# A change to a kernel

A Trainium2 kernel in Tile. Each change is traced through the code before it is run; then its result is given, and at the end why.

## The inputs

From the reference program:

~~~python
kernel_name = 'mk_seq_postln_d2_jaxref_r4_9bc4da'
~~~

The reference program's inputs, by name, type and shape:

~~~text
L0_attn_data: float32 [4, 1024, 1024]
L0_attn_weight: float32 [1024, 1024]
L0_attn_mask: int32 [1024, 1024]
L0_ffn_weight: float32 [1024, 1024]
L0_ffn_bias: float32 [1024]
L0_ffn_lora_A: float32 [3, 16, 1024]
L0_ffn_lora_B: float32 [3, 1024, 16]
L0_ffn_lora_start_indices: int32 [4]
L1_attn_Win: float32 [128, 1024]
L1_attn_bin: float32 [128]
L1_attn_ln1_w: float32 [4, 128]
L1_attn_ln1_b: float32 [4, 128]
L1_attn_phz_re: float32 [4, 128]
L1_attn_phz_im: float32 [4, 128]
L1_attn_lc_re: float32 [4, 128]
L1_attn_lc_im: float32 [4, 128]
L1_attn_sc_lin: float32 [4, 128]
L1_attn_ln2_w: float32 [4, 128]
L1_attn_ln2_b: float32 [4, 128]
L1_attn_W1: float32 [4, 512, 128]
L1_attn_b1: float32 [4, 512]
L1_attn_W2: float32 [4, 128, 512]
L1_attn_b2: float32 [4, 128]
L1_attn_lnl_w: float32 [128]
L1_attn_lnl_b: float32 [128]
L1_attn_Wout: float32 [1024, 128]
L1_attn_bout: float32 [1024]
L1_ffn_W: float32 [1024, 1024]
L1_ffn_b: float32 [1024]
L1_ffn_A: float32 [8, 16, 1024]
L1_ffn_B: float32 [8, 1024, 16]
L1_ffn_router_W: float32 [8, 1024]
L1_ffn_router_b: float32 [8]
~~~

## The kernel

This version passes the check below.

~~~python
from contextlib import ExitStack
from functools import partial
import concourse.bass as bass
import concourse.tile as tile
from concourse import mybir
from concourse._compat import with_exitstack
from concourse.bass import ds
from concourse.masks import make_identity
F32 = mybir.dt.float32
I32 = mybir.dt.int32
AF = mybir.ActivationFunctionType
ALU = mybir.AluOpType
AX = mybir.AxisListType
PSUM = bass.MemoryType.PSUM
P = 128
NB = 4
S = 1024
D = 1024
NT = NB * S // P
TB = S // P
KC = D // P
HF = 512
BLK = 32
N_LORA, R0 = 3, 16
N_EXP, R1 = 8, 16
LORA_SCALE0 = 1.0
LORA_SCALE1 = 2.0
Q_START, Q_STOP = 179, S - 1
DEPTH, DIM, DFF = 4, 128, 512
FC = DFF // P
EPS = 1e-5
U = 512
NU = NB * S // U
HU = U // 2
LAYER = 13
_NAMES = ["ln1_w", "ln1_b", "phz_re", "phz_im", "lc_re", "lc_im", "sc_lin", "ln2_w", "ln2_b", "b2"]
COL = {n: i * DEPTH for i, n in enumerate(_NAMES)}
COL["b1"] = len(_NAMES) * DEPTH
COL["bin"] = COL["b1"] + DEPTH * FC
COL["lnl_w"] = COL["bin"] + 1
COL["lnl_b"] = COL["bin"] + 2
NCOL = COL["bin"] + 3
@with_exitstack
def block_kernel(
    ctx: ExitStack,
    tc: tile.TileContext,
    x_d: bass.AP,
    xT_d: bass.AP,
    w0_d: bass.AP,
    mask_d: bass.AP,
    w1_d: bass.AP,
    bias1_d: bass.AP,
    a1_d: bass.AP,
    b1_d: bass.AP,
    start_d: bass.AP,
    win_d: bass.AP,
    par_d: bass.AP,
    mw1_d: bass.AP,
    mw2_d: bass.AP,
    wout_d: bass.AP,
    bout_d: bass.AP,
    w3_d: bass.AP,
    bias3_d: bass.AP,
    a3_d: bass.AP,
    b3_d: bass.AP,
    rw_d: bass.AP,
    rb_d: bass.AP,
    out_d: bass.AP,
):
    nc = tc.nc
    V, A, G, T = nc.vector, nc.scalar, nc.gpsimd, nc.tensor
    NR0 = N_LORA * R0
    NR1 = N_EXP * R1
    const = ctx.enter_context(tc.tile_pool(name="const", bufs=1))
    small = ctx.enter_context(tc.tile_pool(name="small", bufs=2))
    sb = ctx.enter_context(tc.tile_pool(name="sb", bufs=1))
    def dram(name, shape):
        return tc.dram_tile(shape, F32, name=name)
    a1_s = dram("a1_s", [KC, P, D])
    a3_s = dram("a3_s", [KC, P, D])
    a0q_s = dram("a0q_s", [7, 2, P, 4, HU])
    a1q_s = [dram(f"a1q{b}_s", [7, 2, P, 4, HU]) for b in range(NB)]
    a3q_s = [dram(f"a3q{b}_s", [7, P, 4, HF]) for b in range(NB)]
    lo_s = [dram(f"lo{i}_s", [P, D]) for i in range(4)]
    win_s = dram("win_s", [P, KC, DIM])
    wout_s = dram("wout_s", [P, D])
    bias3_s = dram("bias3_s", [1, D])
    mw_s = [dram(f"mw{l}_s", [P, 2 * DFF]) for l in range(DEPTH)]
    ct_s = [dram(f"ct{l}_s", [P, S]) for l in range(DEPTH)]
    sn_s = [dram(f"sn{l}_s", [P, S]) for l in range(DEPTH)]
    x2_s = [[dram(f"x2_{g}_{i}_s", [P, 2, 4, HU]) for i in range(2)] for g in range(NU)]
    x3_s = [dram(f"x3_{g}_s", [P, 2, 2, 2, 4, P]) for g in range(NU)]
    blocks = const.tile([P, P], F32, name="blocks")
    G.memset(blocks, 0.0)
    for i in range(P // BLK):
        G.memset(blocks[ds(i * BLK, BLK), ds(i * BLK, BLK)], 1.0)
    ident = const.tile([P, P], F32, name="ident")
    make_identity(nc, ident)
    ones = const.tile([P, P], F32, name="ones")
    G.memset(ones, 1.0)
    cen = const.tile([P, P], F32, name="cen")
    V.tensor_scalar(cen, ident, -1.0 / DIM, None, ALU.add)
    avg_d = const.tile([P, 32], F32, name="avg_d")
    G.memset(avg_d, 1.0 / D)
    avg_c = const.tile([P, 32], F32, name="avg_c")
    G.memset(avg_c, 1.0 / DIM)
    eps = const.tile([P, 1], F32, name="eps")
    G.memset(eps, EPS)
    par = const.tile([P, NCOL], F32, name="par")
    nc.sync.dma_start(par, par_d)
    def col(name, i=0):
        return par[:, COL[name] + i : COL[name] + i + 1]
    def cols(name, n=DEPTH):
        return par[:, COL[name] : COL[name] + n]
    rad = const.tile([P, DEPTH], F32, name="rad")
    g1i = const.tile([P, DEPTH], F32, name="g1i")
    g2i = const.tile([P, DEPTH], F32, name="g2i")
    b1c = const.tile([P, DEPTH * FC], F32, name="b1c")
    b2c = const.tile([P, DEPTH], F32, name="b2c")
    binc = const.tile([P, 1], F32, name="binc")
    bias1c = const.tile([P, KC], F32, name="bias1c")
    boutc = const.tile([P, KC], F32, name="boutc")
    csc = const.tile([P, DEPTH, P], F32, name="csc")
    sel = const.tile([P, NB], F32, name="sel")
    own = const.tile([P, N_EXP], F32, name="own")
    rw = const.tile([P, KC, N_EXP], F32, name="rw")
    rb = const.tile([P, N_EXP], F32, name="rb")
    def big(name, shape, tag, bufs):
        return sb.tile(shape, F32, name=name, tag=tag, bufs=bufs)
    def half_tile(name):
        return big(name, [P, U], "act", 8)
    def k8(name, shape):
        return big(name, shape, "k8", 8)
    def whole(name, shape):
        return big(name, shape, "whole", 2)
    def pair(name):
        return big(name, [P, 2, D], "pair", 2)
    def block(name, shape):
        return big(name, shape, "blk", 5)
    def c4(name):
        return big(name, [P, D], "c4", 3)
    stp = ctx.enter_context(tc.tile_pool(name="ps_st", bufs=1, space=PSUM))
    mmp = ctx.enter_context(tc.tile_pool(name="ps_mm", bufs=4, space=PSUM))
    pcp = ctx.enter_context(tc.tile_pool(name="ps_pc", bufs=2, space=PSUM))
    stats = stp.tile([P, 2, HU], F32, name="stats")
    def stat(tag, n):
        return stats[:, ("sd", "sc").index(tag), :n]
    accp = ctx.enter_context(tc.tile_pool(name="ps_acc", bufs=1, space=PSUM))
    def bank():
        return mmp.tile([P, U], F32, name="mm", tag="mm")
    def spot(name):
        return pcp.tile([P, U], F32, name=name, tag="pc")
    def centre_rows(w, n, out=None):
        out = w if out is None else out
        rs = small.tile([P, 1], F32, name="crow", tag="crow", bufs=4)
        k = w.shape[0]
        A.activation(w, w, AF.Identity, accum_out=rs[:k])
        V.tensor_scalar(rs[:k], rs[:k], 1.0 / n, None, ALU.mult)
        V.tensor_scalar(out, w, rs[:k], None, ALU.subtract)
    def rstd_rows(sums, n, avg, tag):
        seg = n // 4
        ps = stat(tag, S // 4)
        for j in range(4):
            T.matmul(
                ps[ds(32 * j, 32), :seg], lhsT=avg, rhs=sums[:, ds(j * seg, seg)],
                start=True, stop=True, tile_position=(0, 32 * j),
            )
        sd = small.tile([P, S // 4], F32, name="sd", tag=tag, bufs=1)
        A.activation(sd[:, :seg], ps[:, :seg], AF.Sqrt, bias=eps)
        V.reciprocal(sd[:, :seg], sd[:, :seg])
        return sd, seg
    def spread(dst, sd, seg):
        for j in range(4):
            G.partition_broadcast(
                dst[:, ds(j * seg, seg)], sd[32 * j : 32 * j + 1, :seg], channels=P
            )
    mark = [None]
    def prep_lora(a_d, b_d, ka, kb, n):
        at = c4("at_raw")
        a = at[:, : KC * n].rearrange("p (c n) -> p c n", n=n)
        nc.sync.dma_start(a, a_d)
        aT = c4("aT")
        for g in range(2):
            tp = spot("aTp")
            for c in range(4):
                T.transpose(tp[:n, ds(c * P, P)], a[:, 4 * g + c, :], ident)
            A.copy(aT[:n, ds(g * HF, HF)], tp[:n, :])
        G.dma_start(lo_s[ka][:n, :], aT[:n, :])
        b = c4("b_raw")
        nc.sync.dma_start(b[:n, :], b_d)
        centre_rows(b[:n, :], D)
        G.dma_start(lo_s[kb][:n, :], b[:n, :])
    prep_lora(a1_d, b1_d, 0, 1, NR0)
    starts = small.tile([P, 4], I32, name="starts", bufs=1)
    nc.sync.dma_start(starts, start_d.partition_broadcast(P))
    startf = small.tile([P, 4], F32, name="startf", bufs=1)
    V.tensor_copy(startf, starts)
    need = small.tile([P, 1], F32, name="need", bufs=1)
    G.memset(need, 2.0)
    for row, n in ((R0, 1), (2 * R0, 2), (64, 0), (64 + R0, 1), (64 + 2 * R0, 2)):
        G.affine_select(
            out=need, in_=need, compare_op=ALU.is_ge, fill=2.0 + n,
            base=row - 1, pattern=[[0, 1]], channel_multiplier=-1,
        )
    for b in range(NB):
        le = small.tile([P, 4], F32, name="le")
        V.tensor_scalar(le, startf, float(b), None, ALU.is_le)
        cnt = small.tile([P, 1], F32, name="cnt")
        V.tensor_reduce(cnt, le, AX.X, ALU.add)
        V.tensor_scalar(
            sel[:, b : b + 1], cnt, need, LORA_SCALE0, ALU.is_equal, ALU.mult
        )
    braw = small.tile([2 * KC, P], F32, name="braw", bufs=1)
    nc.sync.dma_start(braw[:KC, :], bias1_d.rearrange("o (c p) -> (o c) p", p=P))
    nc.sync.dma_start(braw[KC:, :], bout_d.rearrange("o (c p) -> (o c) p", p=P))
    btp = stat("sd", 2 * KC)
    T.transpose(btp, braw, ident[: 2 * KC, : 2 * KC])
    bcol = small.tile([P, 2 * KC], F32, name="bcol", bufs=1)
    V.tensor_copy(bcol, btp)
    def centre_cols(dst, src):
        tot = stat("sd", KC)
        T.matmul(tot, lhsT=ones, rhs=src, start=True, stop=True)
        m = small.tile([P, 1], F32, name="mcol")
        V.tensor_reduce(m, tot, AX.X, ALU.add)
        V.tensor_scalar(m, m, 1.0 / D, None, ALU.mult)
        V.tensor_scalar(dst, src, m, None, ALU.subtract)
    centre_cols(bias1c, bcol[:, :KC])
    SLOTS0 = (0, 5, 4, 1, 6, 2, 3)
    SLOTS1 = (0, 5, 4, 1, 3, 2, 6)
    def left_sums(lo, hi, out, e):
        s1, s2, s3, s4 = out
        e.tensor_tensor(s1, lo[1], hi[1], ALU.add)
        e.tensor_tensor(s2, s1, lo[0], ALU.subtract)
        e.tensor_tensor(s3, lo[0], lo[1], ALU.subtract)
        e.tensor_tensor(s4, hi[0], s2, ALU.subtract)
    def right_sums(lo, hi, out, e):
        t1, t2, t3, t4 = out
        e.tensor_tensor(t1, lo[1], lo[0], ALU.subtract)
        e.tensor_tensor(t2, hi[1], t1, ALU.subtract)
        e.tensor_tensor(t3, hi[1], lo[1], ALU.subtract)
        e.tensor_tensor(t4, hi[0], t2, ALU.subtract)
    def halves(w):
        return [w[:, ds(j * HF, HF)] for j in range(2)]
    def store_operands(q, c, w, s1, s2, s4, dma):
        def put_slot(k, t):
            if len(q.shape) == 5:
                dma(q[k, :, :, c, :].rearrange("o p n -> p o n"),
                    t.rearrange("p (o n) -> p o n", n=HU))
            else:
                dma(q[k, :, c, :], t)
        x, y = halves(w[:, 0, :]), halves(w[:, 1, :])
        for k, t in enumerate((x[0], x[1], y[0], y[1], s1, s2, s4)):
            put_slot(k, t)
    def x_tiles():
        return [k8("xT", [P, U // P, 4, P]) for _ in range(2)]
    xT = x_tiles()
    w0 = [None] * KC
    w0p = []
    first = [bank() for _ in range(4)] + [spot("mm") for _ in range(2)]
    def first_x(c):
        return xT[c // 4][:, :, c % 4, :]
    for n, c in enumerate((0, 4, 1, 5, 2, 6, 3, 7)):
        tag, bufs = (("blk", 5), ("h", 2), ("blk", 5), ("blk", 5))[n % 4]
        mk = sb.tile([P, D], I32, name="mk", tag=tag, bufs=bufs)
        nc.sync.dma_start(mk, mask_d[ds(c * P, P), :])
        if c < 4:
            w0p.append(k8("w0", [P, 2, D]))
        w = w0[c] = w0p[c % 4][:, c // 4, :]
        nc.sync.dma_start(w, w0_d[ds(c * P, P), :])
        nc.sync.dma_start(
            first_x(c), xT_d[ds(0, U // P), :, c, :].rearrange("t p n -> p t n")
        )
        rows = small.tile([P, D // BLK], F32, name="rows", tag="rows")
        V.tensor_reduce(rows, mk.rearrange("p (n j) -> p n j", j=BLK), AX.X, ALU.add)
        sums = stat(("sd", "sc")[n % 2], D // BLK)
        T.matmul(sums, lhsT=blocks, rhs=rows, start=True, stop=True)
        keep = small.tile([P, D // BLK, 1], F32, name="keep", tag="keep")
        V.tensor_scalar(keep.rearrange("p n j -> p (n j)"), sums, 0.0, None, ALU.is_gt)
        w3d = w.rearrange("p (n j) -> p n j", j=BLK)
        V.tensor_tensor(w3d, w3d, keep.to_broadcast([P, D // BLK, BLK]), ALU.mult)
        V.tensor_tensor(w[:, ds(c * P, P)], w[:, ds(c * P, P)], ident, ALU.add)
        centre_rows(w, D)
        for o in range(6):
            T.matmul(
                first[o].rearrange("p (t n) -> p t n", n=P), lhsT=w[:, ds(o * P, P)],
                rhs=first_x(c), start=(n == 0), stop=(n == KC - 1),
            )
    last_pe = [None]
    def in_turn(ins):
        if last_pe[0] is not None:
            tc.add_manual_dep(
                ins.ins, last_pe[0].ins.name,
                mybir.DependencyInfo(
                    mybir.DependencyClass.NoSync, mybir.DependencyReason.DATA
                ),
                reason="dense order",
            )
        last_pe[0] = ins
    def product(ps, lhs, rhs, n):
        for c in range(n):
            ins = T.matmul(ps, lhsT=lhs(c), rhs=rhs(c), start=(c == 0), stop=(c == n - 1))
            if c == 0:
                in_turn(ins)
        return ps
    plan = {}
    taken = {}
    clock = [12]
    def put(at, *pieces):
        plan.setdefault(at, []).extend(pieces)
    def put_in(lo, hi, pieces):
        n, most = len(pieces), 0
        while True:
            free = [k for k in range(lo, hi + 1) for _ in range(most + 1 - taken.get(k, 0))]
            if len(free) >= n:
                break
            most += 1
        for i, piece in enumerate(pieces):
            k = free[i * len(free) // n]
            taken[k] = taken.get(k, 0) + 1
            put(k, piece)
    def tick():
        for piece in plan.pop(clock[0], ()):
            piece()
        clock[0] += 1
    def square_in(z, bias, ssum, start):
        s3 = ssum.rearrange("p (t n) -> p t n", n=HU)
        kw = {} if bias is None else dict(bias=bias)
        if start:
            A.activation(s3, z, AF.Square, **kw)
        else:
            sq = big("sq", [P, U], "sq", 2)
            A.activation(sq.rearrange("p (t n) -> p t n", n=HU), z, AF.Square, **kw)
            V.tensor_tensor(ssum, ssum, sq, ALU.add)
    def norm_rows(ssum):
        rs = big("rs", [P, U], "rs", 2)
        sd, seg = rstd_rows(ssum, U, avg_d, "sd")
        spread(rs, sd, seg)
        return rs
    def z_tiles():
        return [k8("z1", [P, 2, 4, HU]) for _ in range(2)]
    def t_tiles(shape):
        return [k8("tt", [P, 2] + shape) for _ in range(2)]
    def moving(z, t):
        return (z[0][0], t[0][1], t[0][0], t[1][0], z[1][1], z[1][0], t[1][1])
    def t_out(t, cs=None):
        o = [t[0][:, 0], t[0][:, 1], t[1][:, 0], t[1][:, 1]]
        return o if cs is None else [a[:, cs, :] for a in o]
    def project(q, ops, z, after):
        for p in range(2):
            cs = ds(2 * p, 2)
            c11, c12 = z[0][:, 0, cs, :], z[0][:, 1, cs, :]
            c21, c22 = z[1][:, 0, cs, :], z[1][:, 1, cs, :]
            for i in range(7):
                w = block("wq", [P, 4, HU])
                nc.sync.dma_start(w, q[SLOTS0[i], p])
                ps = bank().rearrange("p (o n) -> p o n", n=HU)
                for o in range(2):
                    product(ps[:, o, :], lambda c: w[:, c, ds(o * P, P)], ops[i], 4)
                if i == 0:
                    A.copy(c11, ps)
                elif i == 1:
                    V.tensor_tensor(c21, ps, c11, ALU.add)
                elif i == 2:
                    V.tensor_tensor(c12, ps, c21, ALU.add)
                elif i == 3:
                    V.tensor_tensor(c22, ps, c12, ALU.add)
                    V.tensor_tensor(c21, ps, c21, ALU.add)
                elif i == 4:
                    V.tensor_tensor(c12, ps, c12, ALU.add)
                elif i == 5:
                    V.tensor_tensor(c11, ps, c11, ALU.add)
                    after(p, 0)
                else:
                    V.tensor_tensor(c21, ps, c21, ALU.add)
                    after(p, 1)
                tick()
    def load_x(g):
        x = x_tiles()
        for j in range(2):
            mark[0] = nc.sync.dma_start(
                x[j],
                xT_d[ds(g * (U // P), U // P), :, ds(4 * j, 4), :].rearrange("t p c n -> p t c n"),
            )
        quarter = [[x[j][:, ds(2 * h, 2)] for h in range(2)] for j in range(2)]
        t = t_tiles([2, 4, P])
        right_sums(quarter[0], quarter[1], t_out(t), G)
        return [
            (lambda a: lambda c: a[:, :, c, :])(a) for a in moving(quarter, [[k[:, 0], k[:, 1]] for k in t])
        ]
    def mixed(z, t):
        q = [[z[j][:, h] for h in range(2)] for j in range(2)]
        return [
            (lambda a: lambda c: a[:, c, :])(a) for a in moving(q, [[k[:, 0], k[:, 1]] for k in t])
        ]
    def stage0(ops):
        ssum, z, t = big("ssum", [P, U], "ssum", 2), z_tiles(), t_tiles([4, HU])
        def after(p, j):
            cs = ds(2 * p, 2)
            for c in range(2 * p, 2 * p + 2):
                square_in(z[j][:, :, c, :], None, ssum, p == 0 and j == 0 and c == 0)
            if j:
                right_sums(
                    [z[0][:, h, cs, :] for h in range(2)], [z[1][:, h, cs, :] for h in range(2)],
                    t_out(t, cs), (G, V)[p],
                )
        project(a0q_s, ops, z, after)
        return mixed(z, t), norm_rows(ssum)
    def finish_ln(z, ssum, bias):
        rs = norm_rows(ssum)
        for c in range(KC):
            r = rs if len(z[c].shape) == 2 else rs.rearrange("p (t n) -> p t n", n=HU)
            V.scalar_tensor_tensor(z[c], z[c], bias[:, c : c + 1], r, ALU.add, ALU.mult)
    def stage1(g, ops, rs, q):
        ssum = big("ssum", [P, U], "ssum", 2)
        z = [whole("z2", [P, 2, 4, HU]) for _ in range(2)]
        r4 = rs.rearrange("p (t o n) -> p t o n", o=1, n=HU).to_broadcast([P, 2, 2, HU])
        def after(p, j):
            y = z[j][:, :, ds(2 * p, 2), :]
            V.tensor_tensor(y, y, r4, ALU.mult)
            for c in range(2 * p, 2 * p + 2):
                k = 4 * j + c
                square_in(z[j][:, :, c, :], bias1c[:, k : k + 1], ssum, k == 0)
        project(q, ops, z, after)
        chunks = [z[c // 4][:, :, c % 4, :] for c in range(KC)]
        finish_ln(chunks, ssum, bias1c)
        for j in range(2):
            nc.sync.dma_start(x2_s[g][j], z[j])
        def into():
            if g % 2 == 0:
                hs[g // 2] = big("h", [P, S], "h", 2)
            win = c4("win")
            nc.sync.dma_start(win, win_s.rearrange("p c n -> p (c n)"))
            ps = spot("hp")
            product(
                ps.rearrange("p (t n) -> p t n", n=HU),
                lambda c: win[:, ds(c * DIM, DIM)], lambda c: chunks[c], KC,
            )
            A.activation(hs[g // 2][:, ds((g % 2) * U, U)], ps, AF.Identity, bias=binc)
        return into
    def leave(g):
        st, z = {}, []
        def piece(o):
            if o == 0:
                st["w"] = c4("wout")
                nc.sync.dma_start(st["w"], wout_s)
                st["sum"] = big("ssum", [P, U], "ssum", 2)
            y = half_tile("x3")
            nc.sync.dma_start(
                y.rearrange("p (t n) -> p t n", n=HU), x2_s[g][o // 4][:, :, o % 4, :]
            )
            ps = product(
                spot("mo"), lambda _: st["w"][:, ds(o * P, P)],
                lambda _: hs[g // 2][:, ds((g % 2) * U, U)], 1,
            )
            V.tensor_tensor(y, ps, y, ALU.add)
            square_in(
                y.rearrange("p (t n) -> p t n", n=HU), boutc[:, o : o + 1], st["sum"], o == 0
            )
            z.append(y)
            if o == KC - 1:
                done()
        def done():
            finish_ln(z, st["sum"], boutc)
            if g % 2 == 0:
                qs[g // 2] = small.tile([P, 2, KC], F32, name="qs", tag="qs")
            lo, hi = ((Q_START, U), (0, Q_STOP - U))[g % 2]
            for c in range(KC):
                for i in range(2):
                    nc.sync.dma_start(
                        x3_s[g][:, i, c // 4, :, c % 4, :],
                        z[c][:, ds(i * HU, HU)].rearrange("p (m n) -> p m n", n=P),
                    )
                junk = big("sq", [P, U], "sq", 2)
                A.activation(
                    junk[:, lo:hi], z[c][:, lo:hi], AF.Identity,
                    accum_out=qs[g // 2][:, g % 2, c : c + 1],
                )
        return [partial(piece, o) for o in range(KC)]
    def route(qs):
        q = small.tile([P, KC], F32, name="q", tag="q")
        V.tensor_tensor(q, qs[:, 0, :], qs[:, 1, :], ALU.add)
        V.tensor_scalar(q, q, 1.0 / (Q_STOP - Q_START), None, ALU.mult)
        lg = stat("sd", N_EXP)
        for c in range(KC):
            qr = small.tile([P, P], F32, name="qr", tag="qr")
            V.tensor_scalar(qr, ones, q[:, c : c + 1], None, ALU.mult)
            T.matmul(lg, lhsT=qr, rhs=rw[:, c, :], start=(c == 0), stop=(c == KC - 1))
        e = small.tile([P, N_EXP], F32, name="e", tag="e")
        V.tensor_tensor(e, lg, rb, ALU.add)
        mx = small.tile([P, 1], F32, name="mx", tag="mx")
        V.tensor_reduce(mx, e, AX.X, ALU.max)
        V.tensor_scalar(e, e, mx, None, ALU.subtract)
        A.activation(e, e, AF.Exp)
        tot = small.tile([P, 1], F32, name="tot", tag="tot")
        V.tensor_reduce(tot, e, AX.X, ALU.add)
        V.reciprocal(tot, tot)
        V.tensor_tensor(e, e, own, ALU.mult)
        mine = small.tile([P, 1], F32, name="mine", tag="mine")
        V.tensor_reduce(mine, e, AX.X, ALU.add)
        g = small.tile([P, 1], F32, name="gate", tag="gate")
        V.tensor_scalar(g, mine, tot, LORA_SCALE1, ALU.mult, ALU.mult)
        return g
    def stage3(g, wq, bias3):
        for i in range(2):
            x = [block("x3", [P, 2, 4, P]) for _ in range(2)]
            for j in range(2):
                nc.sync.dma_start(x[j], x3_s[g][:, i, j])
            s12, s4 = (block("s", [P, 2, 4, P]) for _ in range(2))
            left_sums(
                [x[0][:, m] for m in range(2)], [x[1][:, m] for m in range(2)],
                (s12[:, 0], s12[:, 1], x[0][:, 1], s4[:, 0]), G,
            )
            ops = (
                x[0][:, 0], s12[:, 1], s12[:, 0], x[0][:, 1], s4[:, 0], x[1][:, 0], x[1][:, 1]
            )
            z = whole("z4", [P, 2, D])
            (c11, c12), (c21, c22) = (halves(z[:, m, :]) for m in range(2))
            bl, br = halves(bias3)
            st = small.tile([P, 2, 2], F32, name="st4", tag="st4", bufs=4)
            def squares(m, n):
                sq = big("sq", [P, U], "sq", 2)
                A.activation(
                    sq, z[:, m, ds(n * HF, HF)], AF.Square, accum_out=st[:, m, n : n + 1]
                )
            for k in range(7):
                ps = product(bank(), lambda c: ops[k][:, c, :], lambda c: wq[k][:, c, :], 4)
                if k == 0:
                    V.tensor_tensor(c11, ps, bl, ALU.add)
                    V.tensor_tensor(c12, ps, br, ALU.add)
                elif k == 1:
                    V.tensor_tensor(c21, ps, c12, ALU.add)
                elif k == 2:
                    V.tensor_tensor(c12, ps, c21, ALU.add)
                    G.tensor_tensor(c21, c21, bl, ALU.add)
                    G.tensor_tensor(c21, c21, br, ALU.subtract)
                elif k == 3:
                    V.tensor_tensor(c22, ps, c12, ALU.add)
                    squares(1, 1)
                    V.tensor_tensor(c21, ps, c21, ALU.add)
                elif k == 4:
                    V.tensor_tensor(c12, ps, c12, ALU.add)
                    squares(0, 1)
                elif k == 5:
                    V.tensor_tensor(c11, ps, c11, ALU.add)
                    squares(0, 0)
                else:
                    V.tensor_tensor(c21, ps, c21, ALU.add)
                    squares(1, 0)
                tick()
            for m in range(2):
                r = small.tile([P, 1], F32, name="r4", tag="r4", bufs=4)
                V.tensor_scalar(st[:, m, 1:2], st[:, m, 1:2], 1.0 / D, EPS, ALU.mult, ALU.add)
                A.activation(r, st[:, m, 0:1], AF.Sqrt, bias=st[:, m, 1:2], scale=1.0 / D)
                V.reciprocal(r, r)
                V.tensor_scalar(z[:, m, :], z[:, m, :], r, None, ALU.mult)
                nc.sync.dma_start(out_d[ds(g * U + (2 * i + m) * P, P), :], z[:, m, :])
    def merge(w_of, ka, kb, n, gate, sums, q, dma):
        st = {}
        at = (0, 64) if n <= 64 else (0, 0)
        def start():
            st["a"], st["b"] = aT, b = c4("aT"), c4("b")
            for k in sorted(set(at)):
                nc.sync.dma_start(aT[ds(k, n), :], lo_s[ka][:n, :])
                nc.sync.dma_start(b[ds(k, n), :], lo_s[kb][:n, :])
                V.tensor_scalar(b[ds(k, n), :], b[ds(k, n), :], gate(k), None, ALU.mult)
        def add(c, i, js):
            if "a" not in st:
                start()
            if c not in st:
                st[c] = w_of(c)
            for j in js:
                k = at[j]
                ps = product(
                    spot("mg"), lambda _: st["a"][ds(k, n), ds((4 * i + c) * P, P)],
                    lambda _: st["b"][ds(k, n), ds(j * HF, HF)], 1,
                )
                w = st[c][:, i, ds(j * HF, HF)]
                V.tensor_tensor(w, w, ps, ALU.add)
            if i and 1 in js:
                w = st[c]
                s1, s2, s4 = (half_tile("s") for _ in range(3))
                x = halves(w[:, 0, :])
                sums(x, halves(w[:, 1, :]), (s1, s2, x[1], s4), V)
                store_operands(q, c, w, s1, s2, s4, dma)
        if n <= 64:
            return [partial(add, c, i, (0, 1)) for c in range(4) for i in range(2)]
        return [partial(add, c, i, (j,)) for c in range(4) for i in range(2) for j in range(2)]
    def reload(src, c):
        w = pair("w")
        for i in range(2):
            nc.sync.dma_start(w[:, i, :], src[4 * i + c])
        return w
    def channel_rs(h):
        sq = big("csq", [P, S], "t", 2)
        A.activation(sq, h, AF.Square)
        sd, seg = rstd_rows(sq, S, avg_c, "sc")
        rs = big("crs", [P, S], "t", 2)
        spread(rs, sd, seg)
        return rs
    def sequence(b, at):
        st = {}
        def first(l):
            st["ct"], st["sn"] = ct, sn = big("ct", [P, S], "ct", 1), big("sn", [P, S], "sn", 1)
            nc.sync.dma_start(ct, ct_s[l])
            nc.sync.dma_start(sn, sn_s[l])
            st["mw"] = big("mw", [P, 2 * DFF], "mw", 1)
            nc.sync.dma_start(st["mw"], mw_s[l])
            y = channel_rs(hs[b])
            V.tensor_tensor(y, hs[b], y, ALU.mult)
            A.activation(y, y, AF.Silu, bias=col("ln1_b", l), scale=col("ln1_w", l))
            st["u"] = u = big("u", [P, S], "t", 2)
            decay = rad[:, l : l + 1].to_broadcast([P, S])
            V.tensor_tensor(u, ct, y, ALU.mult)
            V.tensor_tensor_scan(u, decay, u, g1i[:, l : l + 1], ALU.mult, ALU.add)
            V.tensor_tensor(y, sn, y, ALU.mult)
            V.tensor_tensor_scan(y, decay, y, g2i[:, l : l + 1], ALU.mult, ALU.add)
            V.tensor_tensor(u, ct, u, ALU.mult)
            V.tensor_tensor(y, sn, y, ALU.mult)
            V.tensor_tensor(u, u, y, ALU.add)
        def convolved(l):
            for j in range(2):
                js = ds(j * HF, HF)
                cv = spot("cv")
                T.matmul(cv, lhsT=csc[:, l, :], rhs=st["u"][:, js], start=True, stop=True)
                V.tensor_tensor(hs[b][:, js], hs[b][:, js], cv, ALU.add)
        def second(l):
            st["y"] = y = channel_rs(hs[b])
            V.tensor_tensor(y, hs[b], y, ALU.mult)
        def forward(l, step):
            mw, items = st["mw"], range(2 * FC)
            for n in items[2 * step - 2 : 2 * step] if step else ():
                j, f = divmod(n, FC)
                if f == 0:
                    st["o"] = accp.tile([P, HF], F32, name="o2", tag="o2")
                T.matmul(
                    st["o"], lhsT=mw[:, ds(DFF + f * DIM, DIM)], rhs=st[n],
                    start=(f == 0), stop=(f == FC - 1),
                )
                if f == FC - 1:
                    hj = hs[b][:, ds(j * HF, HF)]
                    V.scalar_tensor_tensor(hj, st["o"], b2c[:, l : l + 1], hj, ALU.add, ALU.add)
            for n in items[2 * step : 2 * step + 2]:
                j, f = divmod(n, FC)
                a = spot("a_ps")
                T.matmul(
                    a, lhsT=mw[:, ds(f * P, P)], rhs=st["y"][:, ds(j * HF, HF)],
                    start=True, stop=True,
                )
                st[n] = s = big("a_sb", [P, HF], "a_sb", 4)
                A.activation(s, a, AF.Silu, bias=b1c[:, l * FC + f : l * FC + f + 1])
        def final():
            y = channel_rs(hs[b])
            V.tensor_tensor(hs[b], hs[b], y, ALU.mult)
        for l in range(DEPTH):
            base = int(at + LAYER * l)
            put(base, partial(first, l))
            put(base + 5, partial(convolved, l))
            put(base + 6, partial(second, l))
            for step in range(FC + 1):
                put(base + 8 + step, partial(forward, l, step))
            for k in (5, 8, 9, 10, 11, 12):
                taken[base + k] = taken.get(base + k, 0) + 1
        put(int(at + LAYER * DEPTH), final)
    hs, qs = {}, {}
    def adapt1(b, w_of=None, dma=nc.sync.dma_start):
        return merge(
            w_of or partial(reload, a1_s), 0, 1, NR0, lambda k: sel[ds(k, NR0), b : b + 1],
            left_sums, a1q_s[b], dma,
        )
    def adapt3(b):
        return merge(
            partial(reload, a3_s), 2, 3, NR1, lambda k: route(qs[b]),
            right_sums, a3q_s[b], nc.sync.dma_start,
        )
    def after_final(b):
        return 56 * (b + 1) + 5 + LAYER * DEPTH + 2
    for b in range(NB):
        sequence(b, 56 * (b + 1) + 5)
    for g in range(NU):
        at = 28 * g + 31
        taken[at] = taken.get(at, 0) + 1
    for b in range(NB):
        if b:
            put_in(56 * b - 12, 56 * b + 6, adapt1(b))
        at = after_final(b)
        put_in(at, at + (23, 15)[b == 3], leave(2 * b) + leave(2 * b + 1))
        put_in(*((at + 25, at + 41) if b < 3 else (299, 306)), adapt3(b))
    ssum0 = big("ssum", [P, U], "ssum", 2)
    z1, t1 = z_tiles(), t_tiles([4, HU])
    def evict0(o, ps):
        z = z1[o // 4][:, :, o % 4, :]
        A.copy(z, ps.rearrange("p (t n) -> p t n", n=HU))
        square_in(z, None, ssum0, o == 0)
    for o in range(6):
        evict0(o, first[o])
    def prep_weight(dst, src, c, tile_of):
        w = tile_of("w")
        for i in range(2):
            k, wi = 4 * i + c, w[:, i, :]
            mark[0] = nc.sync.dma_start(wi, src[ds(k * P, P), :])
            V.tensor_tensor(wi[:, ds(k * P, P)], wi[:, ds(k * P, P)], ident, ALU.add)
            centre_rows(wi, D)
            G.dma_start(dst[k], wi)
        return w
    w1p = [
        prep_weight(a1_s, w1_d, c, pair if c < 2 else lambda n: whole(n, [P, 2, D]))
        for c in range(4)
    ]
    pieces = adapt1(0, lambda c: w1p[c], G.dma_start)
    for o in (6, 7):
        ps = bank()
        product(
            ps.rearrange("p (t n) -> p t n", n=P), lambda c: w0[c][:, ds(o * P, P)], first_x, KC
        )
        evict0(o, ps)
        for piece in pieces[4 * (o - 6) : 4 * (o - 5)]:
            piece()
        clock[0] += 1
    quarter = [[z1[j][:, h] for h in range(2)] for j in range(2)]
    right_sums(quarter[0], quarter[1], t_out(t1), V)
    rs1 = norm_rows(ssum0)
    win = c4("win_raw")
    win3 = win.rearrange("p (c n) -> p c n", n=DIM)
    nc.sync.dma_start(win3, win_d)
    wr = small.tile([P, KC, 1], F32, name="wr", bufs=1)
    V.tensor_reduce(wr.rearrange("p c o -> p (c o)"), win3, AX.X, ALU.add)
    V.tensor_scalar(wr, wr, 1.0 / DIM, None, ALU.mult)
    V.tensor_tensor(win3, win3, wr.to_broadcast([P, KC, DIM]), ALU.subtract)
    G.dma_start(win_s, win3)
    for dst, src, n in ((binc, cols("bin", 1), 1), (b2c, cols("b2"), DEPTH)):
        cp = stat("sd", DEPTH)
        T.matmul(cp[:, :n], lhsT=cen, rhs=src, start=True, stop=True)
        V.tensor_copy(dst, cp[:, :n])
    for c in range(4):
        w = w0p[c]
        x = halves(w[:, 0, :])
        s1, s2, s4 = (half_tile("s") for _ in range(3))
        left_sums(x, halves(w[:, 1, :]), (s1, s2, x[1], s4), G)
        store_operands(a0q_s, c, w, s1, s2, s4, G.dma_start)
    def enter(g, ops, rs):
        put(28 * g + 31, stage1(g, ops, rs, a1q_s[g // 2]))
    nxt = load_x(1)
    enter(0, mixed(z1, t1), rs1)
    with tc.issue_after(mark[0].ins):
        for l in range(DEPTH):
            V.tensor_scalar(csc[:, l, :], cen, col("sc_lin", l), None, ALU.mult)
            mw = c4("mw_raw")
            nc.sync.dma_start(mw[:, :DFF], mw1_d[l])
            bp = stat("sd", FC)
            for f in range(FC):
                T.matmul(
                    bp[:, f : f + 1], lhsT=mw[:, ds(f * P, P)], rhs=col("ln2_b", l),
                    start=True, stop=True,
                )
            V.tensor_tensor(
                b1c[:, ds(l * FC, FC)], par[:, ds(COL["b1"] + l * FC, FC)], bp, ALU.add
            )
            V.tensor_scalar(mw[:, :DFF], mw[:, :DFF], col("ln2_w", l), None, ALU.mult)
            m2 = mw[:, DFF:].rearrange("p (f n) -> p f n", n=DIM)
            nc.sync.dma_start(m2, mw2_d[l])
            mr = small.tile([P, FC, 1], F32, name="mr")
            V.tensor_reduce(mr.rearrange("p f o -> p (f o)"), m2, AX.X, ALU.add)
            V.tensor_scalar(mr, mr, 1.0 / DIM, None, ALU.mult)
            V.tensor_tensor(m2, m2, mr.to_broadcast([P, FC, DIM]), ALU.subtract)
            G.dma_start(mw_s[l], mw)
        wo = c4("wout_raw")
        nc.sync.dma_start(wo, wout_d)
        op = stat("sd", KC)
        for c in range(KC):
            T.matmul(
                op[:, c : c + 1], lhsT=wo[:, ds(c * P, P)], rhs=col("lnl_b"),
                start=True, stop=True,
            )
        V.tensor_tensor(bcol[:, KC:], bcol[:, KC:], op, ALU.add)
        centre_cols(boutc, bcol[:, KC:])
        V.tensor_scalar(wo, wo, col("lnl_w"), None, ALU.mult)
        centre_rows(wo, D)
        G.dma_start(wout_s, wo)
        NLV = 10
        pc = small.tile([P, NLV, DEPTH], F32, name="pc", bufs=1)
        ps = small.tile([P, NLV, DEPTH], F32, name="ps", bufs=1)
        def new(tag, bufs=None):
            return small.tile([P, DEPTH], F32, name=tag, tag=tag, bufs=bufs)
        re, im = cols("phz_re"), cols("phz_im")
        m, t0, t1 = new("m", 1), new("t0"), new("t1")
        V.tensor_scalar(t0, re, -1.0, None, ALU.mult)
        V.tensor_tensor(m, re, t0, ALU.max)
        V.tensor_tensor(m, m, im, ALU.max)
        V.tensor_scalar(t1, im, -1.0, None, ALU.mult)
        V.tensor_tensor(m, m, t1, ALU.max)
        ms, a, b = new("ms", 1), new("a", 1), new("b", 1)
        V.tensor_scalar(ms, m, 1e-30, None, ALU.max)
        V.reciprocal(ms, ms)
        V.tensor_tensor(a, re, ms, ALU.mult)
        V.tensor_tensor(b, im, ms, ALU.mult)
        def sumsq(dst, u, v):
            w = new("sq4")
            V.tensor_tensor(dst, u, u, ALU.mult)
            V.tensor_tensor(w, v, v, ALU.mult)
            V.tensor_tensor(dst, dst, w, ALU.add)
        q, z, nrm, inv = new("q4", 1), new("z", 1), new("nrm", 1), new("inv", 1)
        sumsq(q, a, b)
        V.tensor_scalar(z, q, 1e-20, None, ALU.is_lt)
        V.tensor_tensor(a, a, z, ALU.add)
        V.tensor_tensor(q, q, z, ALU.add)
        A.activation(nrm, q, AF.Sqrt)
        V.reciprocal(inv, nrm)
        V.tensor_tensor(inv, inv, q, ALU.mult)
        V.tensor_tensor(nrm, nrm, inv, ALU.add)
        V.tensor_scalar(nrm, nrm, 0.5, None, ALU.mult)
        V.reciprocal(inv, nrm)
        V.tensor_tensor(pc[:, 0, :], a, inv, ALU.mult)
        V.tensor_tensor(ps[:, 0, :], b, inv, ALU.mult)
        V.tensor_tensor(nrm, nrm, m, ALU.mult)
        A.activation(rad, nrm, AF.Tanh)
        def unit(c, s):
            f = new("f")
            sumsq(f, c, s)
            V.tensor_scalar(f, f, -0.5, 1.5, ALU.mult, ALU.add)
            V.tensor_tensor(c, c, f, ALU.mult)
            V.tensor_tensor(s, s, f, ALU.mult)
        unit(pc[:, 0, :], ps[:, 0, :])
        for k in range(1, NLV):
            c0, s0, c1, s1 = pc[:, k - 1, :], ps[:, k - 1, :], pc[:, k, :], ps[:, k, :]
            w, v = new("w"), new("v")
            V.tensor_tensor(w, s0, s0, ALU.mult)
            V.tensor_tensor(v, c0, c0, ALU.mult)
            V.tensor_tensor(c1, v, w, ALU.subtract)
            V.scalar_tensor_tensor(s1, c0, 2.0, s0, ALU.mult, ALU.mult)
            unit(c1, s1)
        w, v = new("w"), new("v")
        V.tensor_tensor(w, pc[:, 0, :], cols("lc_re"), ALU.mult)
        V.tensor_tensor(v, ps[:, 0, :], cols("lc_im"), ALU.mult)
        V.tensor_tensor(g1i, w, v, ALU.subtract)
        w, v = new("w"), new("v")
        V.tensor_tensor(w, pc[:, 0, :], cols("lc_im"), ALU.mult)
        V.tensor_tensor(v, ps[:, 0, :], cols("lc_re"), ALU.mult)
        V.tensor_tensor(w, w, v, ALU.add)
        V.tensor_scalar(g2i, w, -1.0, None, ALU.mult)
        for l in range(DEPTH):
            ct, sn = big("ct", [P, S], "ct", 1), big("sn", [P, S], "sn", 1)
            V.memset(ct[:, 0:1], 1.0)
            V.memset(sn[:, 0:1], 0.0)
            for k in range(NLV):
                n = 1 << k
                ck, sk = pc[:, k, l : l + 1], ps[:, k, l : l + 1]
                lo, hi = ds(0, n), ds(n, n)
                w1t = big("w1t", [P, S], "t", 2)
                V.tensor_scalar(w1t[:, :n], sn[:, lo], sk, None, ALU.mult)
                V.scalar_tensor_tensor(
                    ct[:, hi], ct[:, lo], ck, w1t[:, :n], ALU.mult, ALU.subtract
                )
                w2t = big("w2t", [P, S], "t", 2)
                V.tensor_scalar(w2t[:, :n], ct[:, lo], sk, None, ALU.mult)
                V.scalar_tensor_tensor(
                    sn[:, hi], sn[:, lo], ck, w2t[:, :n], ALU.mult, ALU.add
                )
            G.dma_start(ct_s[l], ct)
            G.dma_start(sn_s[l], sn)
        G.memset(own, 1.0)
        G.affine_select(
            out=own, in_=own, compare_op=ALU.is_ge, fill=0.0,
            base=0, pattern=[[-R1, N_EXP]], channel_multiplier=1,
        )
        G.affine_select(
            out=own, in_=own, compare_op=ALU.is_ge, fill=0.0,
            base=R1 - 1, pattern=[[R1, N_EXP]], channel_multiplier=-1,
        )
        nc.sync.dma_start(rw, rw_d)
        nc.sync.dma_start(rb, rb_d.partition_broadcast(P))
    ops, rs = stage0(nxt)
    nxt = load_x(2)
    enter(1, ops, rs)
    with tc.issue_after(mark[0].ins):
        prep_lora(a3_d, b3_d, 2, 3, NR1)
        b3r = c4("b3r")[:1, :]
        nc.sync.dma_start(b3r, bias3_d)
        centre_rows(b3r, D)
        G.dma_start(bias3_s, b3r)
        for c in range(4):
            prep_weight(a3_s, w3_d, c, pair)
    for g in range(2, NU):
        ops, rs = stage0(nxt)
        if g + 1 < NU:
            nxt = load_x(g + 1)
        enter(g, ops, rs)
    bias3 = big("bias3", [P, D], "bias3", 1)
    nc.sync.dma_start(bias3, bias3_s.partition_broadcast(P))
    for g in range(NU):
        if g % 2 == 0:
            wq = []
            for k in range(7):
                w = k8("w3q", [P, 4, HF])
                nc.sync.dma_start(w, a3q_s[g // 2][SLOTS1[k]])
                wq.append(w)
        stage3(g, wq, bias3)
    assert not plan
def _layout(inputs):
    import numpy as np
    g = {k: np.asarray(v) for k, v in inputs.items()}
    def chunked(w):
        return w.reshape(w.shape[0], KC, P).transpose(2, 1, 0)
    x = g["L0_attn_data"].reshape(NB * S, D)
    p = {k[len("L1_attn_"):]: v for k, v in g.items() if k.startswith("L1_attn_")}
    par = [p[n].T for n in _NAMES]
    par.append(p["b1"].reshape(DEPTH * FC, P).T)
    par += [p[n].reshape(DIM, 1) for n in ("bin", "lnl_w", "lnl_b")]
    arrays = {
        "x": x,
        "xT": x.reshape(NT, P, KC, P).transpose(0, 3, 2, 1),
        "w0": g["L0_attn_weight"].T,
        "mask": g["L0_attn_mask"].T,
        "w1": g["L0_ffn_weight"].T,
        "bias1": g["L0_ffn_bias"].reshape(1, D),
        "a1": chunked(g["L0_ffn_lora_A"].reshape(N_LORA * R0, D)),
        "b1": g["L0_ffn_lora_B"].transpose(0, 2, 1).reshape(N_LORA * R0, D),
        "starts": g["L0_ffn_lora_start_indices"].reshape(1, 4),
        "win": chunked(p["Win"]),
        "par": np.concatenate(par, axis=1),
        "mw1": p["W1"].transpose(0, 2, 1),
        "mw2": p["W2"].reshape(DEPTH, DIM, FC, P).transpose(0, 3, 2, 1),
        "wout": p["Wout"].T,
        "bout": p["bout"].reshape(1, D),
        "w3": g["L1_ffn_W"].T,
        "bias3": g["L1_ffn_b"].reshape(1, D),
        "a3": chunked(g["L1_ffn_A"].reshape(N_EXP * R1, D)),
        "b3": g["L1_ffn_B"].transpose(0, 2, 1).reshape(N_EXP * R1, D),
        "rw": chunked(g["L1_ffn_router_W"]),
        "rb": g["L1_ffn_router_b"].reshape(1, N_EXP),
    }
    return {f"in_{k}_dram": np.ascontiguousarray(v) for k, v in arrays.items()}
def kernel(**inputs):
    import concourse.bacc as _bacc
    from concourse.bass_utils import run_bass_kernel_spmd as _run
    nc = _bacc.Bacc("TRN2", target_bir_lowering=False, num_devices=1)
    arrays = _layout(inputs)
    args = [
        nc.dram_tensor(n, a.shape, mybir.dt.from_np(a.dtype), kind="ExternalInput").ap()
        for n, a in arrays.items()
    ]
    args.append(nc.dram_tensor("out_0_dram", (NB * S, D), F32, kind="ExternalOutput").ap())
    with tile.TileContext(nc) as tc:
        block_kernel(tc, *args)
    r = _run(nc, [arrays], core_ids=[0])
    return r.results[0]["out_0_dram"].reshape(NB, S, D)
~~~

## The check

Each version is built for the chip and then run in the instruction-level simulator with its race detector on. The run must end, and the outputs must be finite and agree with the reference within bounds. A version can fail by a data race, a semaphore race, a deadlock, NaN or inf, wrong values, a read of memory that it has not written, or a refusal by the build. The simulator fills memory that was never written with NaN and refuses most reads of bytes that still belong to an earlier tile. Tile gives a tile its slot at its first write; tiles of one tag take their slots in the order in which the code first writes them, while other ready work may be reordered; a deadlock over slots is found when the kernel is built.

## Change 1, to the kernel above

~~~diff
--- before.py
+++ after.py
@@ -138,7 +138,9 @@
     def block(name, shape):
         return big(name, shape, "blk", 5)
     def c4(name):
-        return big(name, [P, D], "c4", 3)
+        return big(name, [P, D], "c4", 2)
+    def rank(name):
+        return big(name, [P, D], "rank", 2)
     stp = ctx.enter_context(tc.tile_pool(name="ps_st", bufs=1, space=PSUM))
     mmp = ctx.enter_context(tc.tile_pool(name="ps_mm", bufs=4, space=PSUM))
     pcp = ctx.enter_context(tc.tile_pool(name="ps_pc", bufs=2, space=PSUM))
@@ -176,10 +178,10 @@
             )
     mark = [None]
     def prep_lora(a_d, b_d, ka, kb, n):
-        at = c4("at_raw")
+        at = rank("at_raw")
         a = at[:, : KC * n].rearrange("p (c n) -> p c n", n=n)
         nc.sync.dma_start(a, a_d)
-        aT = c4("aT")
+        aT = rank("aT")
         for g in range(2):
             tp = spot("aTp")
             for c in range(4):
@@ -430,7 +432,7 @@
                 hs[g // 2] = big("h", [P, S], "h", 2)
             win = c4("win")
             nc.sync.dma_start(win, win_s.rearrange("p c n -> p (c n)"))
-            ps = spot("hp")
+            ps = bank()
             product(
                 ps.rearrange("p (t n) -> p t n", n=HU),
                 lambda c: win[:, ds(c * DIM, DIM)], lambda c: chunks[c], KC,
@@ -449,7 +451,7 @@
                 y.rearrange("p (t n) -> p t n", n=HU), x2_s[g][o // 4][:, :, o % 4, :]
             )
             ps = product(
-                spot("mo"), lambda _: st["w"][:, ds(o * P, P)],
+                bank(), lambda _: st["w"][:, ds(o * P, P)],
                 lambda _: hs[g // 2][:, ds((g % 2) * U, U)], 1,
             )
             V.tensor_tensor(y, ps, y, ALU.add)
@@ -558,7 +560,7 @@
         st = {}
         at = (0, 64) if n <= 64 else (0, 0)
         def start():
-            st["a"], st["b"] = aT, b = c4("aT"), c4("b")
+            st["a"], st["b"] = aT, b = rank("aT"), rank("b")
             for k in sorted(set(at)):
                 nc.sync.dma_start(aT[ds(k, n), :], lo_s[ka][:n, :])
                 nc.sync.dma_start(b[ds(k, n), :], lo_s[kb][:n, :])
@@ -571,7 +573,7 @@
             for j in js:
                 k = at[j]
                 ps = product(
-                    spot("mg"), lambda _: st["a"][ds(k, n), ds((4 * i + c) * P, P)],
+                    bank(), lambda _: st["a"][ds(k, n), ds((4 * i + c) * P, P)],
                     lambda _: st["b"][ds(k, n), ds(j * HF, HF)], 1,
                 )
                 w = st[c][:, i, ds(j * HF, HF)]
@@ -667,24 +669,28 @@
             w_of or partial(reload, a1_s), 0, 1, NR0, lambda k: sel[ds(k, NR0), b : b + 1],
             left_sums, a1q_s[b], dma,
         )
-    def adapt3(b):
-        return merge(
-            partial(reload, a3_s), 2, 3, NR1, lambda k: route(qs[b]),
+    def adapt3(b, lo, hi):
+        gate = {}
+        def weigh():
+            gate[0] = route(qs[b])
+        put(lo, weigh)
+        put_in(lo + 3, hi, merge(
+            partial(reload, a3_s), 2, 3, NR1, lambda k: gate[0],
             right_sums, a3q_s[b], nc.sync.dma_start,
-        )
+        ))
     def after_final(b):
-        return 56 * (b + 1) + 5 + LAYER * DEPTH + 2
+        return 56 * (b + 1) + 7 + LAYER * DEPTH + 2
     for b in range(NB):
-        sequence(b, 56 * (b + 1) + 5)
+        sequence(b, 56 * (b + 1) + 7)
     for g in range(NU):
-        at = 28 * g + 31
+        at = 28 * g + 33
         taken[at] = taken.get(at, 0) + 1
     for b in range(NB):
         if b:
             put_in(56 * b - 12, 56 * b + 6, adapt1(b))
         at = after_final(b)
         put_in(at, at + (23, 15)[b == 3], leave(2 * b) + leave(2 * b + 1))
-        put_in(*((at + 25, at + 41) if b < 3 else (299, 306)), adapt3(b))
+        adapt3(b, *((at + 26, at + 43) if b < 3 else (299, 307)))
     ssum0 = big("ssum", [P, U], "ssum", 2)
     z1, t1 = z_tiles(), t_tiles([4, HU])
     def evict0(o, ps):
@@ -706,7 +712,7 @@
         prep_weight(a1_s, w1_d, c, pair if c < 2 else lambda n: whole(n, [P, 2, D]))
         for c in range(4)
     ]
-    pieces = adapt1(0, lambda c: w1p[c], G.dma_start)
+    pieces = adapt1(0, lambda c: w1p[c], A.dma_start)
     for o in (6, 7):
         ps = bank()
         product(
@@ -736,16 +742,17 @@
         x = halves(w[:, 0, :])
         s1, s2, s4 = (half_tile("s") for _ in range(3))
         left_sums(x, halves(w[:, 1, :]), (s1, s2, x[1], s4), G)
-        store_operands(a0q_s, c, w, s1, s2, s4, G.dma_start)
+        store_operands(a0q_s, c, w, s1, s2, s4, A.dma_start)
     def enter(g, ops, rs):
-        put(28 * g + 31, stage1(g, ops, rs, a1q_s[g // 2]))
-    nxt = load_x(1)
-    enter(0, mixed(z1, t1), rs1)
-    with tc.issue_after(mark[0].ins):
-        for l in range(DEPTH):
+        put(28 * g + 33, stage1(g, ops, rs, a1q_s[g // 2]))
+    def mw_prep(l):
+        def load():
             V.tensor_scalar(csc[:, l, :], cen, col("sc_lin", l), None, ALU.mult)
-            mw = c4("mw_raw")
+            st["mw"] = mw = c4("mw_raw")
             nc.sync.dma_start(mw[:, :DFF], mw1_d[l])
+            nc.sync.dma_start(mw[:, DFF:].rearrange("p (f n) -> p f n", n=DIM), mw2_d[l])
+        def work():
+            mw = st["mw"]
             bp = stat("sd", FC)
             for f in range(FC):
                 T.matmul(
@@ -757,25 +764,33 @@
             )
             V.tensor_scalar(mw[:, :DFF], mw[:, :DFF], col("ln2_w", l), None, ALU.mult)
             m2 = mw[:, DFF:].rearrange("p (f n) -> p f n", n=DIM)
-            nc.sync.dma_start(m2, mw2_d[l])
             mr = small.tile([P, FC, 1], F32, name="mr")
             V.tensor_reduce(mr.rearrange("p f o -> p (f o)"), m2, AX.X, ALU.add)
             V.tensor_scalar(mr, mr, 1.0 / DIM, None, ALU.mult)
             V.tensor_tensor(m2, m2, mr.to_broadcast([P, FC, DIM]), ALU.subtract)
             G.dma_start(mw_s[l], mw)
-        wo = c4("wout_raw")
-        nc.sync.dma_start(wo, wout_d)
-        op = stat("sd", KC)
-        for c in range(KC):
-            T.matmul(
-                op[:, c : c + 1], lhsT=wo[:, ds(c * P, P)], rhs=col("lnl_b"),
-                start=True, stop=True,
-            )
-        V.tensor_tensor(bcol[:, KC:], bcol[:, KC:], op, ALU.add)
-        centre_cols(boutc, bcol[:, KC:])
-        V.tensor_scalar(wo, wo, col("lnl_w"), None, ALU.mult)
-        centre_rows(wo, D)
-        G.dma_start(wout_s, wo)
+        st = {}
+        return load, work
+    def wout_prep():
+        def load():
+            st["wo"] = wo = c4("wout_raw")
+            nc.sync.dma_start(wo, wout_d)
+        def work():
+            wo = st["wo"]
+            op = stat("sd", KC)
+            for c in range(KC):
+                T.matmul(
+                    op[:, c : c + 1], lhsT=wo[:, ds(c * P, P)], rhs=col("lnl_b"),
+                    start=True, stop=True,
+                )
+            V.tensor_tensor(bcol[:, KC:], bcol[:, KC:], op, ALU.add)
+            centre_cols(boutc, bcol[:, KC:])
+            V.tensor_scalar(wo, wo, col("lnl_w"), None, ALU.mult)
+            centre_rows(wo, D)
+            G.dma_start(wout_s, wo)
+        st = {}
+        return load, work
+    def tables():
         NLV = 10
         pc = small.tile([P, NLV, DEPTH], F32, name="pc", bufs=1)
         ps = small.tile([P, NLV, DEPTH], F32, name="ps", bufs=1)
@@ -868,23 +883,30 @@
         )
         nc.sync.dma_start(rw, rw_d)
         nc.sync.dma_start(rb, rb_d.partition_broadcast(P))
-    ops, rs = stage0(nxt)
-    nxt = load_x(2)
-    enter(1, ops, rs)
-    with tc.issue_after(mark[0].ins):
+    def last_prep():
         prep_lora(a3_d, b3_d, 2, 3, NR1)
         b3r = c4("b3r")[:1, :]
         nc.sync.dma_start(b3r, bias3_d)
         centre_rows(b3r, D)
         G.dma_start(bias3_s, b3r)
-        for c in range(4):
-            prep_weight(a3_s, w3_d, c, pair)
+    for n, (load, work) in enumerate([mw_prep(l) for l in range(DEPTH)] + [wout_prep()]):
+        put(24 + 4 * n, load)
+        put(28 + 4 * n, work)
+    put(27, tables)
+    put(66, last_prep)
+    for c in range(4):
+        put(70 + 5 * c, partial(prep_weight, a3_s, w3_d, c, pair))
+    nxt = load_x(1)
+    enter(0, mixed(z1, t1), rs1)
+    ops, rs = stage0(nxt)
+    nxt = load_x(2)
+    enter(1, ops, rs)
     for g in range(2, NU):
         ops, rs = stage0(nxt)
         if g + 1 < NU:
             nxt = load_x(g + 1)
         enter(g, ops, rs)
-    bias3 = big("bias3", [P, D], "bias3", 1)
+    bias3 = c4("bias3")
     nc.sync.dma_start(bias3, bias3_s.partition_broadcast(P))
     for g in range(NU):
         if g % 2 == 0:
~~~

### Trace

1. The hunks, in order.
 - `c4` goes from 3 to 2 slots; a new tag `rank` gets 2 slots of [P, D] (4 KiB each).
 - `prep_lora` puts `at_raw` and `aT` into `rank`; `merge.start` puts `aT` and `b` there.
 - The PSUM tiles of `into`, `leave` and `merge` move from tag `pc` (2 slots) to tag `mm` (4 slots).
 - `adapt3` gets `weigh` at `lo` and its pieces from `lo + 3`. Sequences, `into` and `after_final` move 2 ticks later, with new ranges for `adapt3`.
 - Some stores use `A.dma_start`.
 - Preparation blocks become plan pieces at ticks 24 to 85.
 - `bias3` moves from its own tag to `c4`.

2. Space and operands. `c4` loses 4 KiB, `rank` adds 8 KiB and the `bias3` tag loses 4 KiB, so the growth per partition is 0. The PSUM pools keep their sizes. `A.dma_start` copies fp32 to fp32, and the Trainium skill's DMA page allows plain copies on the ACT queue. Nothing is refused here.

3. Ticks. `clock` starts at 12 and the `o` loop brings it to 14. `enter(g)` evaluates `stage1` first, so it takes ticks 28g+14 to 28g+27; `stage0(g)` takes 28g to 28g+13. `enter(7)` ends with the clock at 224, and `stage3` runs 224 to 335. The `into` pieces at 28g+33 are all still in the future when they are put. The last is at 229.

4. Are the prepared data in time? Loads are at 24, 28, 32, 36, 40 and works at 28, 32, 36, 40, 44. At tick 28 the list is work 0, then load 1. `tables` is at 27. The first reader, `first(0)` of batch 0, is at 63 and needs `ct_s`, `mw_s` and `rad`. `boutc` is written at 44 and read from 117. `a3_s` is complete at 85 and read from 146. These close.

5. `c4` with 2 slots during preparation: load 2 at 32 holds one slot, `win` at 33 takes the other and is finished within its piece, and load 3 comes at 36 after work 2. Closed.

6. `rank` with 2 slots. Do two merges ever overlap? Each merge holds both slots from its first to its last piece. `adapt1(1)` ends by 62 and `last_prep` is at 66, which closes. `adapt3(0)`: `after_final(0)` = 56+7+52+2 = 117, so `lo` = 143, `hi` = 160, and 16 pieces go into 146..160. The sequence of batch 1 has bases 119, 132, 145, 158 and has taken 150 and 153 to 157. With `most` = 0 there are 9 free slots. With `most` = 1 there are 24: 146 to 149 twice, 150 once, 151 and 152 twice, 153 to 157 once, 158 to 160 twice. The index 24i//16 gives 146, 146, 147, 148, 149, 149, 151, 151, 152, 153, 155, 156, 158, 158, 159, 160.

7. `adapt1(3)` goes into `put_in(56 * b - 12, 56 * b + 6, ...)` = 156..174 with 8 pieces. Untaken ticks: 161, 162, 164, 165, 171, 172. The ticks 163, 166 to 170 belong to base 158, 173 to `into(5)`, and 174 to the second piece of `leave(2)` (39//16 = 2 in the list 173, 174, 174). Six is fewer than 8, so `most` = 1. Tick 156 already has 2, so the free list starts with 157. The first piece of `adapt1(3)` is therefore at 157, before the `adapt3(0)` pieces at 158, 158, 159 and 160.

8. What happens at 157? `start()` executes `aT, b = rank("aT"), rank("b")` and writes them by DMA. Both slots hold `adapt3(0)`'s tiles, whose last readers are the products at 158 to 160, reading `st["a"]` and `st["b"]`. Could those later products be scheduled ahead? `product` calls `in_turn`, which adds a dependency from each product's first matmul to the previous one. The product at 158 therefore follows the product at 157, which needs the new `aT`, which needs a slot that the product at 160 must free. That is a closed cycle. In the version before, `adapt3(0)` ended at 156 at the latest, and its piece came ahead of `adapt1(3)` in the list.

9. `bias3 = c4("bias3")` is first written at clock 224 and read by every `stage3`, so it keeps one `c4` slot to the end. `after_final(2)` = 229. Its 24 ticks 229..252 have 9 taken (229, 236, 239 to 243, 249, 252), leaving 15 for 16 pieces, so `most` = 1 and the first free entry is 229. The `leave(4)` piece 0 at 229 takes `wout` in the second slot and keeps it for 8 pieces. `into(7)` is also at 229 but was put later, so it runs after that piece and asks `c4("win")` for a third slot. Its product sits in the `in_turn` chain ahead of the later `leave(4)` products that would release `wout`. That is a second cycle, of the same kind.

10. The gate of batch 3. `after_final(3)` = 56·4+7+52+2 = 285. `leave(6) + leave(7)` gets 285..300, 16 ticks with none taken, so piece i is at 285+i and the last, with `done()` of g = 7, is at 300. `weigh` is at 299. `route(qs[3])` reads `qs[:, 1, :]` before the `accum_out` writes at 300. Those bytes of the tile have no earlier writer. Is it saved by the `taken` counts? No: `adapt3(2)` ends at 272 and no sequence entry passes 282. This would be a read of unwritten or stale bytes when run.

11. PSUM tag `mm`: each new `bank()` in `into`, `leave` or `merge` is evacuated in its own piece, and pieces run at `tick()` after the surrounding `ps` has been read. Four slots suffice, so this closes.

12. Weighing. Steps 8 and 9 are cycles over slots, certain on every schedule because of the dense matmul chain, and they are found when the kernel is built. Step 10 is also a fault, but it would show in the simulated run, which comes later. The forecast is a deadlock, met first on the `rank` slots at tick 157.

Verdict before the run: it deadlocks (chance of passing: 2 in 100).

### Result

The version deadlocked.

~~~text
DeadlockException: Deadlock detected!
Tile aT_5017 (needed by I-5019, InstDMACopy from kernel.py::565) is waiting for a slot of tag 'rank' of pool 'sb' (bufs=2); all of that tag's slots are held by aT_4685, b_4686.
Tile wout_5915 (needed by I-5916, InstDMACopy from kernel.py::447) is waiting for a slot of tag 'c4' of pool 'sb' (bufs=2); all of that tag's slots are held by win_5540, wout_5531.
Tile w_5185 (needed by I-5186, InstDMACopy from kernel.py::593) is waiting for a slot of tag 'pair' of pool 'sb' (bufs=2); all of that tag's slots are held by w_5025, w_5076.
Tile wq_5194 (needed by I-5195, InstDMACopy from kernel.py::357) is waiting for a slot of tag 'blk' of pool 'sb' (bufs=5); all of that tag's slots are held by wq_5034, wq_5085, wq_5105, wq_5161, wq_5173.
Tile ct_6018 (needed by I-6020, InstDMACopy from kernel.py::606) is waiting for a slot of tag 'ct' (without tag= or offset=, a tile's tag is its name) of pool 'sb' (bufs=1); all of that tag's slots are held by ct_5594.
Tile sn_6019 (needed by I-6021, InstDMACopy from kernel.py::607) is waiting for a slot of tag 'sn' (without tag= or offset=, a tile's tag is its name) of pool 'sb' (bufs=1); all of that tag's slots are held by sn_5595.
Tile mw_6022 (needed by I-6023, InstDMACopy from kernel.py::609) is waiting for a slot of tag 'mw' (without tag= or offset=, a tile's tag is its name) of pool 'sb' (bufs=1); all of that tag's slots are held by mw_5598.
If the tiles on a line above must be live at the same time, raise bufs= for their tag or give some of them another tag.
  line 964, in kernel: with tile.TileContext(nc) as tc:
~~~

## Trying a fix

Step 8 found it: `aT_5017` is `adapt1(3)`'s tile, and `aT_4685` and `b_4686` are most likely `adapt3(0)`'s. Starting `adapt1` at `56 * b - 7`, tick 161, supplies disjoint lifetimes. Steps 9 and 10 get their own edits; the `c4` line names no `bias3`.

~~~diff
--- before.py
+++ after.py
@@ -688,7 +688,7 @@
     for b in range(NB):
         if b:
-            put_in(56 * b - 12, 56 * b + 6, adapt1(b))
+            put_in(56 * b - 7, 56 * b + 6, adapt1(b))
         at = after_final(b)
-        put_in(at, at + (23, 15)[b == 3], leave(2 * b) + leave(2 * b + 1))
+        put_in(at, at + (23, 13)[b == 3], leave(2 * b) + leave(2 * b + 1))
         adapt3(b, *((at + 26, at + 43) if b < 3 else (299, 307)))
     ssum0 = big("ssum", [P, U], "ssum", 2)
@@ -745,5 +745,5 @@
         store_operands(a0q_s, c, w, s1, s2, s4, A.dma_start)
     def enter(g, ops, rs):
-        put(28 * g + 33, stage1(g, ops, rs, a1q_s[g // 2]))
+        put(min(28 * g + 33, 28 * NU + 2), stage1(g, ops, rs, a1q_s[g // 2]))
     def mw_prep(l):
         def load():
@@ -907,5 +907,5 @@
             nxt = load_x(g + 1)
         enter(g, ops, rs)
-    bias3 = c4("bias3")
+    bias3 = k8("bias3", [P, D])
     nc.sync.dma_start(bias3, bias3_s.partition_broadcast(P))
     for g in range(NU):
~~~

`adapt1(3)` runs 161 to 172. `bias3` takes the `k8` slot that seven `w3q` tiles leave, adding no space. `leave(7)` ends at 298, before `weigh`. A hidden cycle also closes: `z4` waits for `z2`, held until `into(7)`; at 229 six unread `mm` banks precede it, at 226 three, and its own is the fourth. The `mm` tag is then exactly full, and races remain untested, so passing is likely but not sure. Chance of passing: 72 in 100.

The patched version passed the check.

The patched version passes the check; it was not run on a chip. The patch cures the fault: `adapt1(3)` starts after `adapt3(0)` has ended. Its four changed lines were run only together, and the forecast's `z4` cycle rests on a recount. Given up are five ticks of `adapt1`'s range, two ticks of batch 3's `leave` range and the spare `k8` slot. The `taken` loop still counts `into(7)` at 229 and should count 226.

## Why change 1 failed

The rule that decides it is the one the build names: a tile needs a free slot of its tag. `aT, b = rank("aT"), rank("b")` takes both slots for a whole merge, so two merges must not overlap while `in_turn` chains their products.

Before the change `adapt3(0)` had ticks 140 to 156. Its last piece counted tick 156 as taken, so `put_in` gave `adapt1(3)` the ticks 157 to 170.

On a chip. The build stops while the instructions are being ordered, so no program exists and nothing reaches a chip.

On a chip. The build stops while the instructions are being ordered, so no program exists and nothing reaches a chip.

The trace in hindsight. The trace's forecast was right. Steps 6 to 8 decided it, and their tick lists recount correctly. The last sentence of step 8 is false in one point: before the change the two merges shared no tick's list, because `adapt1(3)` began at 157.

Step 10's limit of 282 is right for the ticks that `taken` counts. `final` of batch 3 is put at 231 + 52 = 283 and is not counted, so the finding stands by the code.

Step 11 is false in "Four slots suffice, so this closes": that the surrounding `ps` has been read holds in the order of the code only. In `stage3(0)` the first read of `ps` writes `z4`, whose tag `whole` is held by `z2` until `into(7)`. By recount, six products of `stage3(0)` precede `into(7)` at 229 and `mm` has four slots.

Step 9 recounts correctly. Its cycle, step 10's early read and the one that step 11 missed were not run by themselves. The patched version has none of them: `bias3` is in `k8`, `leave(7)` ends at 298 before `weigh` at 299, and `into(7)` is at 226.

To carry over. When tiles held across several scheduled pieces move to a tag with fewer slots, or the ranges of those pieces move, compute the first and last tick of every tile of the tag and check whether the tiles live at one time outnumber its slots. Where they do, at least one holder's release must not be ordered behind the use of the tile that waits; here the chained matmuls order them all behind it.
